# Float32 scratch for the GPSIMD receptance mix (`mix_r`) in the channel-mix stage

A Trainium2 kernel in raw Bass for eight cores, reviewed for correctness before it was run.

## The reference

~~~python
import numpy as np
import jax
import jax.numpy as jnp
def _softmax(x, axis=-1):
    return jax.nn.softmax(x, axis=axis)
def _gelu(x):
    return jax.nn.gelu(x, approximate=True)
def _silu(x):
    return jax.nn.silu(x)
def _sigmoid(x):
    return jax.nn.sigmoid(x)
def _layernorm(x, axis=-1, eps=1e-5):
    m = jnp.mean(x, axis=axis, keepdims=True)
    v = jnp.var(x, axis=axis, keepdims=True)
    return (x - m) / jnp.sqrt(v + eps)
def _scatter_add(tgt, idx, src, axis=0):
    return tgt.at[idx].add(src)
def _segment_sum(src, seg, n):
    return jax.ops.segment_sum(src, seg, n)
kernel_name = 'mk_seq_postln_d1_jaxref_1024_683f3a'
def setup_inputs(seed: int = 0):
    np.random.seed(seed)
    _w = jnp.asarray
    def _L0_attn_setup():
        import jax, jax.numpy as jnp
        import numpy as np
        DIM = 1024
        NUM_HEADS = 16
        NUM_KV_HEADS = 2
        HEAD_DIM = DIM // NUM_HEADS
        REPEATS = NUM_HEADS // NUM_KV_HEADS
        WINDOW = 256
        HALF = WINDOW // 2
        BATCH, SEQ = (2, 2048)
        key = jax.random.key(seed)
        ks = jax.random.split(key, 9)
        sc = 1.0 / np.sqrt(DIM)
        return {'x': jax.random.normal(ks[0], (BATCH, SEQ, DIM), jnp.float32), 'Wq': jax.random.normal(ks[1], (DIM, NUM_HEADS * HEAD_DIM), jnp.float32) * sc, 'bq': jax.random.normal(ks[2], (NUM_HEADS * HEAD_DIM,), jnp.float32) * 0.01, 'Wk': jax.random.normal(ks[3], (DIM, NUM_KV_HEADS * HEAD_DIM), jnp.float32) * sc, 'bk': jax.random.normal(ks[4], (NUM_KV_HEADS * HEAD_DIM,), jnp.float32) * 0.01, 'Wv': jax.random.normal(ks[5], (DIM, NUM_KV_HEADS * HEAD_DIM), jnp.float32) * sc, 'bv': jax.random.normal(ks[6], (NUM_KV_HEADS * HEAD_DIM,), jnp.float32) * 0.01, 'Wo': jax.random.normal(ks[7], (DIM, DIM), jnp.float32) * sc, 'bo': jax.random.normal(ks[8], (DIM,), jnp.float32) * 0.01}
    _L0_attn_in = _L0_attn_setup()
    def _L0_ffn_setup():
        import jax, jax.numpy as jnp
        import numpy as np
        DIM = 1024
        def _reference_tuple_inner(x, W_r, W_k, W_v, mu_r, mu_k):
            B, T, C = x.shape
            x_prev = jnp.concatenate([jnp.zeros((B, 1, C), x.dtype), x[:, :-1, :]], axis=1)
            xr = mu_r * x + (1.0 - mu_r) * x_prev
            xk = mu_k * x + (1.0 - mu_k) * x_prev
            r = jax.nn.sigmoid(jnp.einsum('btc,dc->btd', xr, W_r))
            k = jnp.einsum('btc,dc->btd', xk, W_k)
            k_act = jnp.square(jax.nn.relu(k))
            out = r * jnp.einsum('btc,dc->btd', k_act, W_v)
            new_state = x[:, -1, :]
            return (out, new_state)
        key = jax.random.key(seed)
        ks = jax.random.split(key, 6)
        B, T, C = (8, 2048, DIM)
        x = jax.random.normal(ks[0], (B, T, C), dtype=jnp.float32)
        s = 1.0 / np.sqrt(C)
        W_r = jax.random.uniform(ks[1], (C, C), jnp.float32, -s, s)
        W_k = jax.random.uniform(ks[2], (C, C), jnp.float32, -s, s)
        W_v = jax.random.uniform(ks[3], (C, C), jnp.float32, -s, s)
        mu_r = jax.random.uniform(ks[4], (C,), jnp.float32)
        mu_k = jax.random.uniform(ks[5], (C,), jnp.float32)
        return {'x': x, 'W_r': W_r, 'W_k': W_k, 'W_v': W_v, 'mu_r': mu_r, 'mu_k': mu_k}
    _L0_ffn_in = _L0_ffn_setup()
    _d = {
        "L0_attn_x": _L0_attn_in["x"],
        "L0_attn_Wq": _L0_attn_in["Wq"],
        "L0_attn_bq": _L0_attn_in["bq"],
        "L0_attn_Wk": _L0_attn_in["Wk"],
        "L0_attn_bk": _L0_attn_in["bk"],
        "L0_attn_Wv": _L0_attn_in["Wv"],
        "L0_attn_bv": _L0_attn_in["bv"],
        "L0_attn_Wo": _L0_attn_in["Wo"],
        "L0_attn_bo": _L0_attn_in["bo"],
        "L0_ffn_W_r": _L0_ffn_in["W_r"],
        "L0_ffn_W_k": _L0_ffn_in["W_k"],
        "L0_ffn_W_v": _L0_ffn_in["W_v"],
        "L0_ffn_mu_r": _L0_ffn_in["mu_r"],
        "L0_ffn_mu_k": _L0_ffn_in["mu_k"],
    }
    _x0 = _d["L0_attn_x"]
    _d["L0_attn_x"] = jax.random.normal(jax.random.fold_in(jax.random.key(seed), 1), (4, 4096, 1024), dtype=_x0.dtype)
    del _x0
    return _d
def reference(L0_attn_x, L0_attn_Wq, L0_attn_bq, L0_attn_Wk, L0_attn_bk, L0_attn_Wv, L0_attn_bv, L0_attn_Wo, L0_attn_bo, L0_ffn_W_r, L0_ffn_W_k, L0_ffn_W_v, L0_ffn_mu_r, L0_ffn_mu_k):
    def _L0_attn_ref(x, Wq, bq, Wk, bk, Wv, bv, Wo, bo):
        import jax, jax.numpy as jnp
        import numpy as np
        DIM = 1024
        NUM_HEADS = 16
        NUM_KV_HEADS = 2
        HEAD_DIM = DIM // NUM_HEADS
        REPEATS = NUM_HEADS // NUM_KV_HEADS
        WINDOW = 256
        HALF = WINDOW // 2
        BATCH, SEQ = (2, 2048)
        b, s, _ = x.shape
        q = (x @ Wq + bq).reshape(b, s, NUM_HEADS, HEAD_DIM).transpose(0, 2, 1, 3)
        k = (x @ Wk + bk).reshape(b, s, NUM_KV_HEADS, HEAD_DIM).transpose(0, 2, 1, 3)
        v = (x @ Wv + bv).reshape(b, s, NUM_KV_HEADS, HEAD_DIM).transpose(0, 2, 1, 3)
        kp = jnp.pad(k, ((0, 0), (0, 0), (HALF, HALF), (0, 0)))
        vp = jnp.pad(v, ((0, 0), (0, 0), (HALF, HALF), (0, 0)))
        idx = jnp.arange(s)[:, None] + jnp.arange(WINDOW)[None, :]
        k_win = kp[:, :, idx]
        v_win = vp[:, :, idx]
        qg = q.reshape(b, NUM_KV_HEADS, REPEATS, s, HEAD_DIM)
        scores = jnp.einsum('bgrsd,bgswd->bgrsw', qg, k_win)
        probs = jax.nn.softmax(scores, axis=-1)
        out = jnp.einsum('bgrsw,bgswd->bgrsd', probs, v_win)
        out = out.reshape(b, NUM_HEADS, s, HEAD_DIM).transpose(0, 2, 1, 3).reshape(b, s, DIM)
        return out @ Wo + bo
    def _L0_ffn_ref(x, W_r, W_k, W_v, mu_r, mu_k):
        import jax, jax.numpy as jnp
        import numpy as np
        DIM = 1024
        def _reference_tuple_inner(x, W_r, W_k, W_v, mu_r, mu_k):
            B, T, C = x.shape
            x_prev = jnp.concatenate([jnp.zeros((B, 1, C), x.dtype), x[:, :-1, :]], axis=1)
            xr = mu_r * x + (1.0 - mu_r) * x_prev
            xk = mu_k * x + (1.0 - mu_k) * x_prev
            r = jax.nn.sigmoid(jnp.einsum('btc,dc->btd', xr, W_r))
            k = jnp.einsum('btc,dc->btd', xk, W_k)
            k_act = jnp.square(jax.nn.relu(k))
            out = r * jnp.einsum('btc,dc->btd', k_act, W_v)
            new_state = x[:, -1, :]
            return (out, new_state)
        return _reference_tuple_inner(x, W_r, W_k, W_v, mu_r, mu_k)[0]
    x = L0_attn_x
    x = _layernorm(x + _L0_attn_ref(x, L0_attn_Wq, L0_attn_bq, L0_attn_Wk, L0_attn_bk, L0_attn_Wv, L0_attn_bv, L0_attn_Wo, L0_attn_bo), axis=-1)
    x = _layernorm(x + _L0_ffn_ref(x, L0_ffn_W_r, L0_ffn_W_k, L0_ffn_W_v, L0_ffn_mu_r, L0_ffn_mu_k), axis=-1)
    return x
~~~

## The kernel before

This version passed the check below.

~~~python
import numpy as np
import concourse.bass as bass
import concourse.mybir as mybir
from concourse.bass_utils import run_bass_kernel_spmd
from contextlib import ExitStack
F32 = mybir.dt.float32
BF16 = mybir.dt.bfloat16
AF = mybir.ActivationFunctionType
ALU = mybir.AluOpType
D = 1024
KC = 8
B_ = 4
S = 4096
T = 2048
NT = 17
NB = 33
NKEY = 19
XC = 192 + T + 128
NP = 4 * NB
NH = 8
F0 = 54
FP = 14
NSLOT = F0 + FP * NH + 6
BIG = 1.0e30
XW = (512, 512, 512, 512, 320)
QLO = (128, 0, 0, 0, 0)
QHI = (512, 512, 512, 512, 192)
GSLOT = (None, 4, 20, 32, 44)
BT = 18
def plan_units():
    units, slot_units = [], {n: [] for n in range(-1, NSLOT)}
    def put(n, u):
        slot_units[n].append(len(units))
        units.append(u)
    put(-1, ("K", 0, 0))
    for dc in range(3):
        put(-1, ("q", 0, dc))
    todo = {0: [("q", 0, 3), ("q", 0, 4)], 1: [("q", 0, 5), ("q", 0, 6)], 2: [("q", 0, 7), ("V", 0, 0)]}
    todo.update({3: [("W", 0, 0)], 4: [("W", 0, 1)]})
    for g in range(1, 5):
        free = [n for n in range(GSLOT[g], NSLOT) if n not in (15, 16, 18, 19)]
        us = [("K", g, 0), ("V", g, 0), ("W", g, 0), ("W", g, 1)] + [("q", g, dc) for dc in range(8)]
        for n, u in zip(free, us):
            todo.setdefault(n, []).append(u)
    ffn = [("k", j) for j in range(4)] + [(a, t, nh) for a in "rv" for t in range(2) for nh in range(2)]
    for n in range(NSLOT):
        for u in todo.get(n, ()):
            put(n, u)
        tau, i = divmod(n - 10, 8)
        if 1 <= tau < NT and i in (0, 1):
            put(n, ("o", tau, i))
        if n in (15, 16):
            put(n, ("o", 0, n - 15))
        b, i = divmod(n - 2, 4)
        if 0 <= b < BT and n > 2:
            if n == 3:
                put(n, ("T", 0, 0))
            put(n, ("Tt"[i % 2], b, i // 2))
        h, f = divmod(n - F0, FP)
        if 0 <= h < NH and f < 12:
            u = ffn[f]
            put(n, ("k", h, u[1]) if u[0] == "k" else (u[0], 2 * h + u[1], u[2]))
    return units, slot_units
UNITS, SLOT = plan_units()
INDEX = {u: k for k, u in enumerate(UNITS)}
def plan_rows():
    used, sq1, y, sq2, fin = set(), [], [], [], []
    def place(n):
        while n in used and n < NP:
            n += 1
        used.add(n)
        return n
    tau = r = 0
    while tau < NT or r < 2 * NH:
        first = 17 if tau == 0 else 8 * tau + 12
        second = F0 + FP * (r // 2) + 11 + 2 * (r % 2)
        if r == 2 * NH or (tau < NT and first <= second):
            sq1.append(place(first))
            y.append(place(sq1[-1] + 2))
            tau += 1
        else:
            sq2.append(place(second))
            fin.append(place(sq2[-1] + 2))
            r += 1
    return sq1, y, sq2, fin
SQ1, YOUT, SQ2, FIN = plan_rows()
def plan_y():
    slots = {}
    for tau in range(NT):
        h = max(tau - 1, 0) // 2
        free = F0 + FP * (h - 1) - 9 if h >= 1 else 0
        slots.setdefault(max(YOUT[tau] + 1, free), []).append(tau)
    return slots
YT = plan_y()
BY_ACT = "KVqkrT"
ACT_COUNT, DVE_COUNT = [], []
for _u in UNITS:
    ACT_COUNT.append((ACT_COUNT[-1] if ACT_COUNT else 0) + (_u[0] in BY_ACT))
    DVE_COUNT.append((DVE_COUNT[-1] if DVE_COUNT else 0) + (_u[0] not in BY_ACT))
def build_nc():
    nc = bass.Bass("TRN2", target_bir_lowering=False)
    st = ExitStack()
    def dram(name, shape, kind="ExternalInput"):
        return nc.dram_tensor(name, shape, F32, kind=kind)
    def sb(name, shape, dt=BF16):
        return st.enter_context(nc.sbuf_tensor(name, shape, dt))
    def sem(name):
        return st.enter_context(nc.semaphore(name))
    xt_in = [dram("xt%d" % g, [4, 128, 2, XW[g]]) for g in range(5)]
    xres = dram("xres", [NT * 128, D])
    wq_in = dram("wq", [4, 128, KC, 256])
    wk_in = dram("wk", [128, KC, 128])
    wv_in = dram("wv", [128, KC, 128])
    wo_in = dram("wo", [KC, 128, D])
    wr_in = dram("wr", [KC, 128, D])
    wkf_in = dram("wkf", [KC, 128, D])
    wvf_in = dram("wvf", [KC, 128, D])
    cols_in = dram("cols", [128, 32])
    bo_in = dram("bo", [128, D])
    mask_in = dram("mask", [128, 2, 64])
    ident_in = dram("ident", [128, 256])
    out = dram("out", [T, D], "ExternalOutput")
    bufx = sb("bufx", [128, 2, KC, 512])
    bufq = sb("bufq", [128, KC, D])
    w16k = sb("w16k", [128, KC, 128])
    w16v = sb("w16v", [128, KC, 128])
    w16o = sb("w16o", [128, KC, D])
    w16r = sb("w16r", [128, KC, D])
    w16kf = sb("w16kf", [128, KC, D])
    w16vf = sb("w16vf", [128, KC, D])
    qy = sb("qy", [128, NT, 8, 128])
    k16 = sb("k16", [128, XC])
    vt = sb("vt", [128, 64 + XC + 64])
    v16 = sb("v16", [128, 2, NKEY, 128])
    p16 = sb("p16", [128, 2, 2, 2, 2, 320])
    pt = sb("pt", [128, 2, 2, 2, 5, 128])
    ao = sb("ao", [128, 2, 8, 128])
    zx = sb("zx", [128, 2, D], F32)
    yT = sb("yT", [128, 2, KC, 272])
    zb = sb("zb", [128, 2, D], F32)
    junk = sb("junk", [128, D])
    mask = sb("mask_s", [128, 2, 64])
    ident = sb("ident_s", [128, 256])
    cols = sb("cols_s", [128, 32], F32)
    bkm = sb("bkm", [128, 4], F32)
    nmax = sb("nmax", [128, 4, 2], F32)
    sall = sb("sall", [128, 2, 8], F32)
    rall = sb("rall", [128, 2, 8], F32)
    st1 = sb("st1", [128, 2, 12], F32)
    st2 = sb("st2", [128, 2, 12], F32)
    mhalf = sb("mhalf", [128, 1], F32)
    psc = st.enter_context(nc.psum_tensor("psc", [128, 4, 512], F32))
    po = st.enter_context(nc.psum_tensor("po", [128, 512], F32))
    pm = st.enter_context(nc.psum_tensor("pm", [128, 3, 512], F32))
    pm16 = pm[:, :, :].bitcast(BF16)
    xt = bufx
    krelu = vt[:, 0:1024].rearrange("p (a b) -> p a b", b=512)
    wq = [bufq[:, 2 * j:2 * j + 2, :].rearrange("p a (b c) -> p (a b) c", c=256) for j in range(4)]
    rows64, eye = ident[:, 0:128], ident[:, 128:256]
    qb = qy[:, :, :, :].rearrange("p t a b -> p (t a b)").rearrange("p (s a b) -> p s a b", a=8, b=64)
    xr = [bufx[:, 1 - h, 0:4, :].rearrange("p a (b c) -> p (a b) c", c=256) for h in range(2)]
    xk = [bufx[:, 1 - h, 4:8, :].rearrange("p a (b c) -> p (a b) c", c=256) for h in range(2)]
    kact = [bufq[:, 2 * h:2 * h + 2, :].rearrange("p a (b c) -> p (a b) c", c=256) for h in range(2)]
    th = [bufq[:, 4 + 2 * h:6 + 2 * h, :].bitcast(F32).rearrange("p a b -> p (a b)") for h in range(2)]
    bq_s, bk_s, bv_s = cols[:, 0:8], cols[:, 8:9], cols[:, 9:10]
    m_lo, m_hi = cols[:, 10:11], cols[:, 11:12]
    mur_s, muk_s = cols[:, 12:20], cols[:, 20:28]
    d_cols, d_mask, d_ident = sem("d_cols"), sem("d_mask"), sem("d_ident")
    d_bo = [sem("d_bo%d" % j) for j in range(2)]
    d_wk, d_wv, d_wo = sem("d_wk"), sem("d_wv"), sem("d_wo")
    d_wr, d_wkf, d_wvf = sem("d_wr"), sem("d_wkf"), sem("d_wvf")
    d_wq = [sem("d_wq%d" % j) for j in range(4)]
    d_xt = [sem("d_xt%d" % g) for g in range(5)]
    d_xres = [sem("d_xres%d" % j) for j in range(2)]
    d_out = [sem("d_out%d" % j) for j in range(2)]
    d_pt = [[sem("d_pt%d%d" % (r, j)) for j in range(2)] for r in range(2)]
    d_yT = [sem("d_yT%d" % j) for j in range(2)]
    s_qk, s_mm, s_av, s_lo = sem("s_qk"), sem("s_mm"), sem("s_av"), sem("s_lo")
    s_cst, s_mx, s_rc, s_nm = sem("s_cst"), sem("s_mx"), sem("s_rc"), sem("s_nm")
    s_ed, s_z2, s_pc, s_d, s_xk = sem("s_ed"), sem("s_z2"), sem("s_pc"), sem("s_d"), sem("s_xk")
    s_ka, s_xr = sem("s_ka"), sem("s_xr")
    s_ex, s_ea, s_ao, s_sq1 = sem("s_ex"), sem("s_ea"), sem("s_ao"), sem("s_sq1")
    s_y, s_sq2, s_o = sem("s_y"), sem("s_sq2"), sem("s_o")
    s_p, s_ln1, s_ln2 = sem("s_p"), sem("s_ln1"), sem("s_ln2")
    def key_group(b):
        return min((64 * b + 319) // 512, 4)
    def value_group(b):
        return min((b // 2 + 2 + b % 2) // 4, 4)
    def tensor(e):
        def qk(n):
            b, j = divmod(n, 4)
            if j == 0:
                e.wait_ge(s_ea, ACT_COUNT[INDEX[("K", key_group(b), 0)]])
            if b % 8 == 6 or b == 0:
                e.wait_ge(s_ea, ACT_COUNT[INDEX[("q", (b + 2) // 8, 2 * j + 1)]])
            if n >= 2:
                e.wait_ge(s_ex, n - 1)
            for g in range(2):
                e.matmul(psc[:, 2 * (n % 2) + g, 0:320],
                         qb[64 * g:64 * g + 64, b + 1, 2 * j:2 * j + 2, :],
                         k16[64 * g:64 * g + 64, 64 * b:64 * b + 320],
                         start=True, stop=False)
            for g in range(2):
                edges = psc[:, 2 * (n % 2) + g, 0:320].rearrange("p (c w) -> p c w", w=64)[:, 0:5:4, :]
                mm = e.matmul(edges, rows64[64 * g:64 * g + 64, :], mask[64 * g:64 * g + 64, :, :],
                              start=False, stop=True)
            mm.then_inc(s_qk, 1)
        def unit(u):
            kind, a, b = UNITS[u]
            bank = u % 3
            if u >= 3:
                if UNITS[u - 3][0] in BY_ACT:
                    e.wait_ge(s_ea, ACT_COUNT[u - 3])
                else:
                    e.wait_ge(s_ed, DVE_COUNT[u - 3])
            if kind in "Tt":
                g = "Tt".index(kind)
                if kind == "T":
                    e.wait_ge(s_nm, 2 * a + b + 1)
                src = p16[:, a % 2, b, g, :, :].rearrange("p s w -> p (s w)")
                for c in range(5):
                    mm = e.transpose(pm16[:, bank, 128 * c:128 * c + 128], src[:, 128 * c:128 * c + 128], eye)
            elif kind == "W":
                e.wait_ge(s_ea, ACT_COUNT[INDEX[("V", a, 0)]])
                if a == 0:
                    e.wait_ge(s_cst, 1)
                for c in range(-(-XW[a] // 128)):
                    lo = 512 * a + 64 - 64 * b + 128 * c
                    mm = e.transpose(pm16[:, bank, 128 * c:128 * c + 128], vt[:, lo:lo + 128], eye)
            elif kind in "KV":
                w, w_sem = (w16k, d_wk) if kind == "K" else (w16v, d_wv)
                if kind == "K":
                    e.wait_ge(d_xt[a], 64)
                if a == 0:
                    e.wait_ge(w_sem, 16)
                for kc in range(KC):
                    mm = e.matmul(pm[:, bank, 0:XW[a]], w[:, kc, :], xt[:, a % 2, kc, 0:XW[a]],
                                  start=(kc == 0), stop=(kc == KC - 1))
            elif kind == "q":
                if a == 0 and b % 2 == 0:
                    e.wait_ge(d_wq[b // 2], 16)
                for kc in range(KC):
                    mm = e.matmul(pm[:, bank, 0:QHI[a] - QLO[a]],
                                  wq[b // 2][:, kc, 128 * (b % 2):128 * (b % 2) + 128],
                                  xt[:, a % 2, kc, QLO[a]:QHI[a]],
                                  start=(kc == 0), stop=(kc == KC - 1))
            elif kind == "o":
                if b == 0:
                    e.wait_ge(s_ao, 2 * a + 1)
                if a == 0 and b == 0:
                    e.wait_ge(s_cst, 1)
                if a == 0 and b == 0:
                    e.wait_ge(d_wo, 128)
                for kc in range(KC):
                    mm = e.matmul(pm[:, bank, :], ao[:, a % 2, kc, :], w16o[:, kc, 512 * b:512 * b + 512],
                                  start=(kc == 0), stop=(kc == KC - 1))
            elif kind == "k":
                if b == 0:
                    e.wait_ge(s_xk, 8 * a + 8)
                if a == 0 and b == 0:
                    e.wait_ge(d_wkf, 128)
                for j in range(2):
                    dc = 2 * b + j
                    for kc in range(KC):
                        mm = e.matmul(pm[:, bank, 256 * j:256 * j + 256],
                                      w16kf[:, kc, 128 * dc:128 * dc + 128],
                                      xk[a % 2][:, kc, :],
                                      start=(kc == 0), stop=(kc == KC - 1))
            elif kind == "r":
                if a % 2 == 0 and b == 0:
                    e.wait_ge(s_xr, 8 * (a // 2) + 8)
                if a == 0 and b == 0:
                    e.wait_ge(d_wr, 128)
                for kc in range(KC):
                    mm = e.matmul(pm[:, bank, :],
                                  xr[(a // 2) % 2][:, kc, 128 * (a % 2):128 * (a % 2) + 128],
                                  w16r[:, kc, 512 * b:512 * b + 512],
                                  start=(kc == 0), stop=(kc == KC - 1))
            else:
                if a % 2 == 0 and b == 0:
                    e.wait_ge(s_ka, 4 * (a // 2) + 4)
                if a == 0 and b == 0:
                    e.wait_ge(d_wvf, 128)
                for kc in range(KC):
                    mm = e.matmul(pm[:, bank, :],
                                  kact[(a // 2) % 2][:, kc, 128 * (a % 2):128 * (a % 2) + 128],
                                  w16vf[:, kc, 512 * b:512 * b + 512],
                                  start=(kc == 0), stop=(kc == KC - 1))
            mm.then_inc(s_mm, 1)
        def av(b):
            r, k = b % 2, b // 2
            if b < BT:
                e.wait_ge(s_ea, ACT_COUNT[INDEX[("T", b, 1)]])
                e.wait_ge(s_ed, DVE_COUNT[INDEX[("t", b, 1)]])
            else:
                e.wait_ge(d_pt[r][0], 16 * ((b - BT) // 2 + 1))
                e.wait_ge(d_pt[r][1], 16 * ((b - BT) // 2 + 1))
            e.wait_ge(s_ed, DVE_COUNT[INDEX[("W", value_group(b), 1)]])
            if b >= 1:
                e.wait_ge(s_ao, b)
            even = [(0, 64, 2, k + r + 2), (0, 128, 0, k + r), (0, 128, 1, k + r + 1)]
            odd = [(0, 128, 3, k + 1), (0, 128, 4, k + 2), (64, 128, 2, k)]
            for kind, parts in enumerate((even, odd)):
                for m, (lo, hi, c, vc) in enumerate(parts):
                    if lo == 64:
                        e.wait_ge(s_lo, b + 1)
                    for g in range(2):
                        mm = e.matmul(po[64 * g:64 * g + 64, :].rearrange("p (s k q) -> p k s q", k=2, q=128)[:, kind, :, :],
                                      v16[lo:hi, (b + kind) % 2, vc, 64 * g:64 * g + 64],
                                      pt[lo:hi, r, :, g, c, :],
                                      start=(m == 0), stop=(m == 2),
                                      tile_position=(lo, 64 * g), skip_group_check=True)
                    if hi == 64:
                        mm.then_inc(s_lo, 1)
            mm.then_inc(s_av, 1)
        for u in SLOT[-1]:
            unit(u)
        e.wait_ge(d_mask, 16)
        e.wait_ge(d_ident, 16)
        qk(0)
        for n in range(NSLOT):
            if n < 3:
                for u in SLOT[n]:
                    unit(u)
            if n + 1 < NP:
                qk(n + 1)
            if n >= 3:
                for u in SLOT[n]:
                    unit(u)
            b, i = divmod(n - 7, 4)
            if 0 <= b < NB and i == 0:
                av(b)
    def scalar(e):
        e.add_instruction(mybir.InstLoadActFuncSet(
            name=nc.get_next_instruction_name(), act_func_set_id=0, ins=[], outs=[]))
        def exp_step(n):
            b, j = divmod(n, 4)
            e.wait_ge(s_mx, n + 1)
            if 2 <= b < BT + 2 and j % 2 == 0:
                e.wait_ge(s_mm, INDEX[("t", b - 2, j // 2)] + 1)
            if b >= BT + 2 and j % 2 == 0:
                e.wait_ge(d_pt[b % 2][j // 2], 16 * ((b - BT) // 2))
            for g in range(2):
                a = e.activation(p16[:, b % 2, j // 2, g, j % 2, :], psc[:, 2 * (n % 2) + g, 0:320], AF.Exp,
                                 bias=nmax[:, n % 4, g:g + 1],
                                 accum_out=sall[:, b % 2, 2 * j + g:2 * j + g + 1])
            a.then_inc(s_ex, 1)
        def evac(u):
            kind, a, b = UNITS[u]
            if kind not in BY_ACT:
                return
            src = pm[:, u % 3, :]
            e.wait_ge(s_mm, u + 1)
            if kind == "T":
                if a >= 2:
                    e.wait_ge(s_av, a - 1)
                e.activation(pt[:, a % 2, b, 0, :, :], pm16[:, u % 3, 0:640].rearrange("p (c q) -> p c q", q=128),
                             AF.Copy).then_inc(s_ea, 1)
            elif kind in "KV":
                if a == 0 and kind == "K":
                    e.wait_ge(s_cst, 1)
                if kind == "K":
                    dst = k16[:, 512 * a:512 * a + XW[a]]
                else:
                    dst = vt[:, 64 + 512 * a:64 + 512 * a + XW[a]]
                bias = bk_s if kind == "K" else bv_s
                edge = bkm[:, 0:2] if kind == "K" else bkm[:, 2:4]
                if a == 0:
                    e.activation(dst[:, 0:192], src[:, 0:192], AF.Identity, bias=edge[:, 0:1])
                    e.activation(dst[:, 192:512], src[:, 192:512], AF.Identity,
                                 bias=bias).then_inc(s_ea, 1)
                elif a == 4:
                    e.activation(dst[:, 0:192], src[:, 0:192], AF.Identity, bias=bias)
                    e.activation(dst[:, 192:320], src[:, 192:320], AF.Identity,
                                 bias=edge[:, 1:2]).then_inc(s_ea, 1)
                else:
                    e.activation(dst, src, AF.Identity, bias=bias).then_inc(s_ea, 1)
            elif kind == "q":
                w = QHI[a] - QLO[a]
                b0 = (512 * a + QLO[a] - 128) // 64
                e.activation(qb[:, b0 + 1:b0 + 1 + w // 64, b, :],
                             src[:, 0:w].rearrange("p (t c) -> p t c", c=64),
                             AF.Identity, bias=bq_s[:, b:b + 1]).then_inc(s_ea, 1)
            elif kind == "k":
                if a == 0 and b == 0:
                    e.wait_ge(s_mm, INDEX[("W", 1, 1)] + 1)
                if 4 * a + b >= 2:
                    e.wait_ge(s_ka, 4 * a + b - 1)
                e.activation(krelu[:, b % 2, :], src, AF.Relu).then_inc(s_ea, 1)
            else:
                if a >= 2 and b == 0:
                    e.wait_ge(s_ed, DVE_COUNT[INDEX[("v", a - 2, 1)]])
                e.activation(th[a % 2][:, 512 * b:512 * b + 512], src, AF.Tanh,
                             scale=0.5).then_inc(s_ea, 1)
        def ao_out(b):
            tau, half = divmod(b + 1, 2)
            e.wait_ge(s_av, b + 1)
            if tau >= 2 and half == 0:
                e.wait_ge(s_mm, INDEX[("o", tau - 2, 1)] + 1)
            e.activation(ao[:, tau % 2, :, 64 * half:64 * half + 64],
                         po[:, :].rearrange("p (a q) -> p a q", q=64), AF.Copy).then_inc(s_ao, 1)
        def square(u):
            kind, a, b = UNITS[u]
            if kind != "k":
                return
            e.wait_ge(s_ea, ACT_COUNT[u])
            if a >= 2 and b == 0:
                e.wait_ge(s_mm, INDEX[("v", 2 * (a - 2) + 1, 1)] + 1)
            e.activation(kact[a % 2][:, 2 * b:2 * b + 2, :],
                         krelu[:, b % 2, :].rearrange("p (a b) -> p a b", b=256),
                         AF.Square).then_inc(s_ka, 1)
        def squares_1(tau):
            before = sum(1 for m in SQ2 if m < SQ1[tau])
            e.wait_ge(s_ed, DVE_COUNT[INDEX[("o", tau, 1)]])
            if tau >= 1:
                e.wait_ge(s_sq1, tau)
            if before >= 1:
                e.wait_ge(s_sq2, before)
            if tau >= 2:
                e.wait_ge(s_ln1, tau - 1)
            e.activation(junk[:, :], zx[:, tau % 2, :], AF.Square,
                         accum_out=st1[:, tau % 2, 2:3]).then_inc(s_sq1, 1)
        def rows_y(tau):
            e.wait_ge(s_ln1, tau + 1)
            e.activation(qy[:, tau, :, :].rearrange("p a b -> p (a b)"), zx[:, tau % 2, :],
                         AF.Identity, scale=st1[:, tau % 2, 8:9],
                         bias=st1[:, tau % 2, 9:10]).then_inc(s_y, 1)
        def squares_2(r):
            before = sum(1 for m in SQ1 if m <= SQ2[r])
            e.wait_ge(s_z2, r + 1)
            e.wait_ge(s_sq1, before)
            if r >= 1:
                e.wait_ge(s_sq2, r)
            if r >= 2:
                e.wait_ge(s_ln2, r - 1)
            e.activation(junk[:, :], zb[:, r % 2, :], AF.Square,
                         accum_out=st2[:, r % 2, 2:3]).then_inc(s_sq2, 1)
        def rows_out(r):
            e.wait_ge(s_ln2, r + 1)
            e.activation(zb[:, r % 2, :], zb[:, r % 2, :], AF.Identity,
                         scale=st2[:, r % 2, 8:9], bias=st2[:, r % 2, 9:10]).then_inc(s_o, 1)
        for u in SLOT[-1]:
            evac(u)
        exp_step(0)
        for n in range(NSLOT):
            if n < 3:
                for u in SLOT[n]:
                    evac(u)
            if n + 1 < NP:
                exp_step(n + 1)
            for u in SLOT[n - 1]:
                square(u)
            b, i = divmod(n - 8, 4)
            if 0 <= b < NB and i == 0:
                ao_out(b)
            if n in SQ1:
                squares_1(SQ1.index(n))
            if n in YOUT:
                rows_y(YOUT.index(n))
            if n in SQ2:
                squares_2(SQ2.index(n))
            if n in FIN:
                rows_out(FIN.index(n))
            if n >= 3:
                for u in SLOT[n]:
                    evac(u)
    def vector(e):
        e.memset(vt[:, 0:64], 0.0)
        e.memset(vt[:, 64 + XC:128 + XC], 0.0)
        e.memset(ao[:, 0, :, 0:64], 0.0)
        e.memset(mhalf[:, :], -0.5)
        e.wait_ge(d_cols, 16)
        e.tensor_tensor(bkm[:, 0:1], bk_s, m_lo, ALU.mult)
        e.tensor_tensor(bkm[:, 1:2], bk_s, m_hi, ALU.mult)
        e.tensor_tensor(bkm[:, 2:3], bv_s, m_lo, ALU.mult)
        e.tensor_tensor(bkm[:, 3:4], bv_s, m_hi, ALU.mult).then_inc(s_cst, 1)
        def max_step(n):
            e.wait_ge(s_qk, n + 1)
            e.tensor_reduce(nmax[:, n % 4, :], psc[:, 2 * (n % 2):2 * (n % 2) + 2, 0:320],
                            mybir.AxisListType.X, ALU.max, negate=True).then_inc(s_mx, 1)
        def normalise(b, pair):
            e.wait_ge(s_ex, 4 * b + 2 * pair + 2)
            e.reciprocal(rall[:, b % 2, 4 * pair:4 * pair + 4],
                         sall[:, b % 2, 4 * pair:4 * pair + 4]).then_inc(s_rc, 1)
            e.wait_ge(s_rc, 2 * b + pair + 1)
            for j in range(2):
                for g in range(2):
                    part = p16[:, b % 2, pair, g, j, :]
                    r = 4 * pair + 2 * j + g
                    t = e.tensor_scalar(part, part, rall[:, b % 2, r:r + 1], None, ALU.mult)
            t.then_inc(s_nm, 1)
        def evac(u):
            kind, a, b = UNITS[u]
            if kind in BY_ACT:
                return
            src = pm[:, u % 3, :]
            e.wait_ge(s_mm, u + 1)
            if kind == "t":
                if a >= 2:
                    e.wait_ge(s_av, a - 1)
                e.tensor_copy(pt[:, a % 2, b, 1, :, :],
                              pm16[:, u % 3, 0:640].rearrange("p (c q) -> p c q", q=128)).then_inc(s_ed, 1)
            elif kind == "W":
                chunks = -(-XW[a] // 128)
                e.tensor_copy(v16[:, b, 4 * a:4 * a + chunks, :],
                              pm16[:, u % 3, 0:128 * chunks].rearrange("p (c q) -> p c q", q=128)).then_inc(s_ed, 1)
            elif kind == "o":
                z = zx[:, a % 2, 512 * b:512 * b + 512]
                if b == 0:
                    e.wait_ge(d_xres[a % 2], 16 * (a // 2 + 1))
                    if a >= 2:
                        e.wait_ge(s_ln1, a - 1)
                e.scalar_tensor_tensor(z, src, 1.0, z, ALU.mult, ALU.add,
                                       accum_out=st1[:, a % 2, b:b + 1]).then_inc(s_ed, 1)
            else:
                e.wait_ge(s_ea, ACT_COUNT[INDEX[("r", a, b)]])
                if a >= 2 and b == 0:
                    e.wait_ge(d_out[a % 2], 16 * (a // 2))
                e.scalar_tensor_tensor(zb[:, a % 2, 512 * b:512 * b + 512],
                                       th[a % 2][:, 512 * b:512 * b + 512], 1.0, src,
                                       ALU.add, ALU.mult).then_inc(s_ed, 1)
        def second_sum(r):
            e.wait_ge(s_ed, DVE_COUNT[INDEX[("v", r, 1)]])
            if r >= 2:
                e.wait_ge(s_ln2, r - 1)
            e.scalar_tensor_tensor(zb[:, r % 2, :], zb[:, r % 2, :], 0.5,
                                   qy[:, r + 1, :, :].rearrange("p a b -> p (a b)"),
                                   ALU.mult, ALU.add,
                                   accum_out=st2[:, r % 2, 0:1]).then_inc(s_z2, 1)
        def shift_diff(h):
            par = h % 2
            e.wait_ge(d_yT[par], 16 * (2 * (h // 2) + 2 + par))
            if h == 0:
                e.wait_ge(d_yT[1], 16)
            if h < 2:
                e.wait_ge(s_mm, INDEX[("q", 3 + h, 7)] + 1)
            e.tensor_copy(yT[:, par, :, 15:16], yT[:, 1 - par, :, 271:272]).then_inc(s_pc, 1)
            if h >= 2:
                e.wait_ge(s_mm, INDEX[("r", 2 * (h - 2) + 1, 1)] + 1)
            e.wait_ge(s_pc, h + 1)
            e.tensor_tensor(xr[par][:, :, :], yT[:, par, :, 16:272], yT[:, par, :, 15:271],
                            ALU.subtract).then_inc(s_d, 1)
        def mix_k(h, c):
            par = h % 2
            if c == 0:
                e.wait_ge(s_d, h + 1)
            e.scalar_tensor_tensor(xk[par][:, c, :], xr[par][:, c, :], muk_s[:, c:c + 1],
                                   yT[:, par, c, 15:271], ALU.mult, ALU.add).then_inc(s_xk, 1)
        max_step(0)
        for n in range(NSLOT):
            if n + 1 < NP:
                max_step(n + 1)
            b, i = divmod(n - 1, 4)
            if 0 <= b < NB and i in (0, 2):
                normalise(b, i // 2)
            for u in SLOT[n - 1]:
                if UNITS[u][0] == "v" and UNITS[u][2] == 1:
                    second_sum(UNITS[u][1])
            h, c = divmod(n - F0 + 10, FP)
            if 0 <= h < NH and c < 8:
                if c == 0:
                    shift_diff(h)
                mix_k(h, c)
            for u in SLOT[n]:
                evac(u)
    def gpsimd(e):
        def x_piece(g, j):
            e.dma_start(xt[:, g % 2, 2 * j:2 * j + 2, 0:XW[g]], xt_in[g].ap()[j]).then_inc(d_xt[g], 16)
        def wq_piece(j):
            e.dma_start(wq[j], wq_in.ap()[j]).then_inc(d_wq[j], 16)
        def add_xres(tau):
            e.wait_ge(d_bo[tau % 2], 16 * (tau // 2 + 1))
            e.dma_start(zx[:, tau % 2, :], xres.ap()[128 * tau:128 * tau + 128, :],
                        accum_op=ALU.add).then_inc(d_xres[tau % 2], 16)
        def wo_piece(c):
            e.dma_start(w16o[:, c, :], wo_in.ap()[c]).then_inc(d_wo, 16)
        e.dma_start(w16k[:, :, :], wk_in.ap()).then_inc(d_wk, 16)
        for j in range(4):
            x_piece(0, j)
        e.wait_ge(d_wk, 16)
        wq_piece(0)
        e.dma_start(mask[:, :, :], mask_in.ap()).then_inc(d_mask, 16)
        e.dma_start(ident[:, :], ident_in.ap()).then_inc(d_ident, 16)
        wq_piece(1)
        e.wait_ge(d_xt[0], 64)
        wq_piece(2)
        e.wait_ge(d_wq[0], 16)
        wq_piece(3)
        e.wait_ge(d_wq[1], 16)
        e.dma_start(w16v[:, :, :], wv_in.ap()).then_inc(d_wv, 16)
        for j in range(4):
            x_piece(1, j)
        e.wait_ge(d_wq[2], 16)
        for c in range(2):
            wo_piece(c)
        e.wait_ge(d_wq[3], 16)
        for c in range(2, 5):
            wo_piece(c)
        e.wait_ge(d_xt[1], 64)
        for c in range(5, 8):
            wo_piece(c)
        for j in range(2):
            add_xres(j)
        def small(ins, s=s_p):
            nonlocal n_p
            n_p += 1
            ins.then_inc(s, 1)
            e.wait_ge(s_p, n_p)
        n_p = 0
        def layer_norm(stat, two, masked, done):
            total = stat[:, 0:1]
            if two:
                small(e.tensor_tensor(stat[:, 3:4], stat[:, 0:1], stat[:, 1:2], ALU.add))
                total = stat[:, 3:4]
            small(e.tensor_scalar(stat[:, 4:5], total, -1.0 / D, 0.0, ALU.mult, ALU.add))
            small(e.tensor_tensor(stat[:, 5:6], stat[:, 4:5], stat[:, 4:5], ALU.mult))
            small(e.tensor_scalar(stat[:, 6:7], stat[:, 2:3], 1.0 / D, 1e-5, ALU.mult, ALU.add))
            small(e.tensor_tensor(stat[:, 7:8], stat[:, 6:7], stat[:, 5:6], ALU.subtract))
            if masked:
                small(e.tensor_tensor(stat[:, 10:11], stat[:, 7:8], mhalf[:, :], ALU.pow))
                small(e.tensor_tensor(stat[:, 8:9], stat[:, 10:11], m_lo, ALU.mult))
            else:
                small(e.tensor_tensor(stat[:, 8:9], stat[:, 7:8], mhalf[:, :], ALU.pow))
            e.tensor_tensor(stat[:, 9:10], stat[:, 4:5], stat[:, 8:9], ALU.mult).then_inc(done, 1)
        def mix_r(h, c):
            par = h % 2
            e.wait_ge(s_xk, 8 * h + c + 1)
            small(e.tensor_scalar(xr[par][:, c, :], xr[par][:, c, :], mur_s[:, c:c + 1], None, ALU.mult))
            e.tensor_tensor(xr[par][:, c, :], xr[par][:, c, :], yT[:, par, c, 15:271], ALU.add).then_inc(s_xr, 1)
        e.wait_ge(s_cst, 1)
        for n in range(NSLOT):
            if n - 1 in SQ1:
                tau = SQ1.index(n - 1)
                e.wait_ge(s_sq1, tau + 1)
                layer_norm(st1[:, tau % 2, :], True, tau == 0, s_ln1)
            if n - 6 in YOUT[:NT - 2]:
                add_xres(YOUT.index(n - 6) + 2)
            piece = 3 * (n // 4 - 2) + n % 4 if n >= 8 and n % 4 < 3 else -1
            if 0 <= piece < 36:
                e.wait_ge(s_ex, n)
            if 0 <= piece < 4:
                if piece == 0:
                    e.wait_ge(s_mm, INDEX[("q", 0, 7)] + 1)
                x_piece(2, piece)
            if 4 <= piece < 9:
                e.dma_start(w16kf[:, piece - 4, :], wkf_in.ap()[piece - 4]).then_inc(d_wkf, 16)
            if 9 <= piece < 13:
                if piece == 9:
                    e.wait_ge(s_mm, INDEX[("q", 1, 7)] + 1)
                x_piece(3, piece - 9)
            if 13 <= piece < 16:
                e.dma_start(w16kf[:, piece - 8, :], wkf_in.ap()[piece - 8]).then_inc(d_wkf, 16)
            if 16 <= piece < 19:
                e.dma_start(w16r[:, piece - 16, :], wr_in.ap()[piece - 16]).then_inc(d_wr, 16)
            if 19 <= piece < 23:
                if piece == 19:
                    e.wait_ge(s_mm, INDEX[("q", 2, 7)] + 1)
                x_piece(4, piece - 19)
            if 23 <= piece < 28:
                e.dma_start(w16r[:, piece - 20, :], wr_in.ap()[piece - 20]).then_inc(d_wr, 16)
            if 28 <= piece < 36:
                e.dma_start(w16vf[:, piece - 28, :], wvf_in.ap()[piece - 28]).then_inc(d_wvf, 16)
            h, c = divmod(n - F0 + 6, FP)
            if 0 <= h < NH and c < 8:
                mix_r(h, c)
            if n - 1 in SQ2:
                r = SQ2.index(n - 1)
                e.wait_ge(s_sq2, r + 1)
                layer_norm(st2[:, r % 2, :], False, False, s_ln2)
    def sync(e):
        e.dma_start(cols[:, :], cols_in.ap()).then_inc(d_cols, 16)
        e.wait_ge(d_xt[1], 64)
        for j in range(2):
            e.dma_start(zx[:, j, :], bo_in.ap()).then_inc(d_bo[j], 16)
        def p_transpose(b, pair):
            r = b % 2
            e.wait_ge(s_nm, 2 * b + pair + 1)
            e.wait_ge(s_av, b - 1)
            if b >= BT + 2:
                e.wait_ge(d_pt[r][pair], 16 * ((b - BT) // 2))
            e.dma_start(pt[:, r, pair, :, :, :].rearrange("p g c q -> p (g c) q"),
                        p16[:, r, pair, :, :, :].rearrange("p g s w -> p (g s w)"),
                        transpose=True).then_inc(d_pt[r][pair], 16)
        def y_transpose(tau, par, col, before):
            e.wait_ge(s_y, tau + 1)
            if before >= 1:
                e.wait_ge(d_yT[par], 16 * before)
            e.dma_start(yT[:, par, :, 16 + col:144 + col], qy[:, tau, :, :],
                        transpose=True).then_inc(d_yT[par], 16)
        for n in range(NSLOT):
            b, j = divmod(n - 1, 4)
            if BT <= b < NB and j in (0, 2):
                p_transpose(b, j // 2)
            for tau in YT.get(n, ()):
                if tau == 0:
                    y_transpose(0, 1, 128, 0)
                    continue
                h, half = divmod(tau - 1, 2)
                par = h % 2
                if half == 0 and h >= 1:
                    e.wait_ge(s_pc, h)
                if half == 0 and h >= 2:
                    e.wait_ge(s_xr, 8 * h - 8)
                y_transpose(tau, par, 128 * half, 2 * (h // 2) + par + half)
            if n - 1 in YOUT[:NT - 2]:
                tau = YOUT.index(n - 1)
                e.wait_ge(s_y, tau + 1)
                e.dma_start(zx[:, tau % 2, :], bo_in.ap()).then_inc(d_bo[tau % 2], 16)
            if n - 1 in FIN:
                r = FIN.index(n - 1)
                e.wait_ge(s_o, r + 1)
                if r >= 2:
                    e.wait_ge(d_out[r % 2], 16 * (r // 2))
                e.dma_start(out.ap()[128 * r:128 * r + 128, :], zb[:, r % 2, :]) \
                    .then_inc(d_out[r % 2], 16)
        e.wait_ge(d_out[0], 16 * NH)
        e.wait_ge(d_out[1], 16 * NH)
    with nc.Block() as block:
        @block.sync
        def _(e):
            sync(e)
        @block.gpsimd
        def _(e):
            gpsimd(e)
        @block.tensor
        def _(e):
            tensor(e)
        @block.scalar
        def _(e):
            scalar(e)
        @block.vector
        def _(e):
            vector(e)
    st.close()
    nc.finalize()
    return nc
_NC_CACHE = None
def _get_nc():
    global _NC_CACHE
    if _NC_CACHE is None:
        _NC_CACHE = build_nc()
    return _NC_CACHE
def _by_chunks(w):
    return np.ascontiguousarray(w.reshape(KC, 128, w.shape[1]))
def _rows_first(w):
    n = w.shape[1]
    return np.ascontiguousarray(w.reshape(KC, 128, n).transpose(1, 0, 2))
def _host_inputs(L0_attn_x, L0_attn_Wq, L0_attn_bq, L0_attn_Wk, L0_attn_bk,
                 L0_attn_Wv, L0_attn_bv, L0_attn_Wo, L0_attn_bo,
                 L0_ffn_W_r, L0_ffn_W_k, L0_ffn_W_v, L0_ffn_mu_r, L0_ffn_mu_k):
    x = np.ascontiguousarray(np.asarray(L0_attn_x, dtype=np.float32))
    heads = np.array([h for i in range(8) for h in (i, 8 + i)])
    order = (heads[:, None] * 64 + np.arange(64)[None, :]).reshape(-1)
    wq = _rows_first(np.asarray(L0_attn_Wq, np.float32)[:, order])
    r = np.arange(128)[:, None] % 64
    w = np.arange(64)[None, :]
    mask = np.stack([np.where(w >= r, 0.0, -BIG), np.where(w < r, 0.0, -BIG)], 1).astype(np.float32)
    shared = dict(
        wq=np.ascontiguousarray(wq.reshape(128, KC, 4, 256).transpose(2, 0, 1, 3)),
        wk=_rows_first(np.asarray(L0_attn_Wk, np.float32)),
        wv=_rows_first(np.asarray(L0_attn_Wv, np.float32)),
        wo=_by_chunks(np.asarray(L0_attn_Wo, np.float32)[order, :]),
        wr=_by_chunks(np.asarray(L0_ffn_W_r, np.float32).T),
        wkf=_by_chunks(np.asarray(L0_ffn_W_k, np.float32).T),
        wvf=_by_chunks(np.asarray(L0_ffn_W_v, np.float32).T),
        bo=np.ascontiguousarray(np.tile(np.asarray(L0_attn_bo, np.float32).reshape(1, D), (128, 1))),
        mask=mask,
        ident=np.concatenate([np.tile(np.eye(64, dtype=np.float32), (2, 2)),
                              np.eye(128, dtype=np.float32)], 1),
    )
    bq = np.asarray(L0_attn_bq, np.float32)[order].reshape(8, 128).T
    in_maps = []
    for core in range(8):
        b, h = divmod(core, 2)
        t0 = h * T
        lo = t0 - 192
        xp = np.zeros((XC, D), dtype=np.float32)
        s_lo, s_hi = max(lo, 0), min(lo + XC, S)
        xp[s_lo - lo:s_hi - lo, :] = x[b, s_lo:s_hi, :]
        xT = np.ascontiguousarray(xp.T).reshape(KC, 128, XC).transpose(1, 0, 2)
        cols = np.zeros((128, 32), dtype=np.float32)
        cols[:, 0:8] = bq
        cols[:, 8] = np.asarray(L0_attn_bk, np.float32)
        cols[:, 9] = np.asarray(L0_attn_bv, np.float32)
        cols[:, 10] = 0.0 if h == 0 else 1.0
        cols[:, 11] = 1.0 if h == 0 else 0.0
        cols[:, 12:20] = np.asarray(L0_ffn_mu_r, np.float32).reshape(8, 128).T
        cols[:, 20:28] = np.asarray(L0_ffn_mu_k, np.float32).reshape(8, 128).T
        m = dict(shared)
        for g in range(5):
            xg = xT[:, :, 512 * g:512 * g + XW[g]].reshape(128, 4, 2, XW[g])
            m["xt%d" % g] = np.ascontiguousarray(xg.transpose(1, 0, 2, 3))
        m["xres"] = np.ascontiguousarray(xp[64:64 + NT * 128, :])
        m["cols"] = cols
        in_maps.append(m)
    return in_maps
def kernel(**inputs):
    in_maps = _host_inputs(**inputs)
    nc = _get_nc()
    res = run_bass_kernel_spmd(nc, in_maps, core_ids=list(range(8)))
    full = np.empty((B_, S, D), dtype=np.float32)
    for core in range(8):
        b, h = divmod(core, 2)
        full[b, h * T:(h + 1) * T, :] = np.asarray(res.results[core]["out"])
    return full
~~~

## The change

The receptance mix computes `y_prev + mu_r * (y - y_prev)` on GPSIMD in two instructions. It used to store the product back into the bf16 `xr` tile between them. The change adds a float32 tile `part` of 256 columns, writes the scaled difference there, and has the add read it, so the result is rounded to bf16 only once. The semaphores `s_xk`, `s_p` and `s_xr` keep their counts, and the tile costs 1 KiB per partition.

~~~diff
--- before.py
+++ after.py
@@ -148,8 +148,9 @@
     rall = sb("rall", [128, 2, 8], F32)
     st1 = sb("st1", [128, 2, 12], F32)
     st2 = sb("st2", [128, 2, 12], F32)
     mhalf = sb("mhalf", [128, 1], F32)
+    part = sb("part", [128, 256], F32)
     psc = st.enter_context(nc.psum_tensor("psc", [128, 4, 512], F32))
     po = st.enter_context(nc.psum_tensor("po", [128, 512], F32))
     pm = st.enter_context(nc.psum_tensor("pm", [128, 3, 512], F32))
     pm16 = pm[:, :, :].bitcast(BF16)
@@ -624,10 +625,10 @@
             e.tensor_tensor(stat[:, 9:10], stat[:, 4:5], stat[:, 8:9], ALU.mult).then_inc(done, 1)
         def mix_r(h, c):
             par = h % 2
             e.wait_ge(s_xk, 8 * h + c + 1)
-            small(e.tensor_scalar(xr[par][:, c, :], xr[par][:, c, :], mur_s[:, c:c + 1], None, ALU.mult))
-            e.tensor_tensor(xr[par][:, c, :], xr[par][:, c, :], yT[:, par, c, 15:271], ALU.add).then_inc(s_xr, 1)
+            small(e.tensor_scalar(part[:, :], xr[par][:, c, :], mur_s[:, c:c + 1], None, ALU.mult))
+            e.tensor_tensor(xr[par][:, c, :], part[:, :], yT[:, par, c, 15:271], ALU.add).then_inc(s_xr, 1)
         e.wait_ge(s_cst, 1)
         for n in range(NSLOT):
             if n - 1 in SQ1:
                 tau = SQ1.index(n - 1)
~~~

## The check

The check is the build for the chip, then a run in the instruction-level simulator with its race detector on. The run must end, and the outputs must be finite and agree with the reference within bounds. The ways it can end:

A. it passes
B. a data race: two accesses to the same memory (SBUF, PSUM or DRAM) that nothing orders, a PSUM bank conflict among them
C. a semaphore race: a wait that different increments can meet, or an increment or clear that is not ordered with a wait and can change what the wait sees
D. deadlock or hang: instructions wait on each other for ever, whether the build finds the cycle, the simulator stops, or the run times out
E. NaN or inf turns up in an output or on the way
F. wrong values: finite, but they differ from the reference by more than the check allows
G. a read of memory that was never written or still holds another tile's data, or an access out of bounds
H. the build refuses the kernel: no space, an operand or instruction that the hardware rules do not allow, or a check of the builder such as low-precision accumulation
I. the chip stops the program with an error

## The review, before the run

**Scope.** Only `mix_r` and one allocation change. Each of the 64 trips (h 0..7, c 0..7) runs a `tensor_scalar` that writes `part`, then a `tensor_tensor` that reads it and writes `xr[par][:, c, :]`.

**Read after write on `part`.** `small(...)` attaches `s_p` to the multiply, and GPSIMD waits for `n_p` before the add. Safe.

**Write after write on `part`.** The same wait means each multiply has completed before the next multiply issues. Safe.

**Write after read on `part`.** This is the new hazard.
- The add of trip c increments only `s_xr`, and GPSIMD never waits on `s_xr`.
- Trip c+1 starts with `e.wait_ge(s_xk, 8 * h + c + 2)`. That is raised by `mix_k` on VectorE, which needs `s_d` and nothing from `mix_r`.
- The next `small` multiply then overwrites all 256 columns of the one `part` tile.
- The old code had no such hazard, because each c used its own `xr` slice.

**First instance.** With F0 = 54, `mix_r(0,0)` runs at n = 48 and `mix_r(0,1)` at n = 49. Between them GPSIMD meets piece 31: `e.wait_ge(s_ex, 49)` and a weight DMA. `s_ex` comes from the exponentials, which do not depend on `s_xr`. No layer norm falls there: tau = 5 has SQ1 near 52 and so runs at n = 53, where its `s_p` waits could cover one pair by in-order completion.

**Across h.** `mix_r(h+1,0)` runs at n = F0+14h+8. The second layer norm of h, whose `s_sq2` wait would imply `s_xr` of h, comes no earlier than F0+14h+12. `shift_diff(h+1)` reaches back only to the r units of h-1. Neither of these two gives the pair a semaphore chain through `s_xr`; a first layer norm that falls between the two trips can cover it.

**Does same-engine order suffice?** The passing version suggests it is not relied on.
- `krelu` is written and read on ScalarE alone, yet its Relu has `e.wait_ge(s_ka, 4 * a + b - 1)`. The square's own `s_ea` wait already covers write after write; the `s_ka` wait names the earlier square, as a wait for write after read would.
- `junk` on ScalarE likewise has `s_sq1` and `s_sq2` waits for write after write.
- No unguarded same-engine overwrite was found elsewhere. `rall`, `sall`, `nmax`, `st1` and `st2` are each closed by a chain through another engine.

The Trainium skill's GPSIMD Engine Reference says consecutive Pool instructions are not a barrier between cores. Here both instructions use the same partitions on the same cores, so values would probably survive. A detector that wants a semaphore would still report it. If the detector lets an engine's program order cover write after read, this version passes.

**Checked and found safe.**
- `xr`: the multiply still waits for `mix_k` of the same c, and the add's write is signalled by `s_xr` to the r units.
- `yT` reuse: `y_transpose` still waits `s_xr` at 8h-8.
- Counts: one `s_p` and one `s_xr` per trip, as before.
- Names: `part` inside `normalise` is local and does not shadow the GPSIMD closure.
- Space: the tiles sum to about 209.7 kB, and 1 KiB more gives about 210.7 kB. The Trainium skill's SBUF page gives roughly 208 KiB usable, which is 212,992 bytes.
- Shapes: [128, 256] on all operands. Mixed float32 and bf16 elementwise inputs already occur in the kernel, on VectorE.
- Initialisation: every column of `part` is written before it is read.
- Numerics: one bf16 rounding fewer, so no worse.

**Least trusted place.** The single-slot `part` between the add of one trip and the multiply of the next. Waiting for `s_xr` at 8h+c before the multiply would close it, as would two slots with a wait two trips back.

Chances: A 25, B 69, C 1, D 1, E 0.5, F 1, G 0.5, H 2, I 0.

Forecast: B

## The result

The version failed with a data race.

~~~text
RaceCondition: Single-core race (core 0)
WRITE(part) without proper synchronization with prior op READ(part) which is Pool instruction #103, but this WRITE is only synchronized with Pool instructions through #102.
Prior Instruction I-492 :  PL TensorTensor out=[dt.bfloat16@bufx_set+4096:[[8192, 128], [1, 256]]] in=[dt.float32@part_set:[[256, 128], [1, 256]], dt.bfloat16@yT_set+15:[[4352, 128], [1, 256]]] op=AluOpType.add  update:S[s_xr]++1
Current Instruction I-496 :  PL TensorScalarPtr out=[dt.float32@part_set:[[256, 128], [1, 256]]] in=[dt.bfloat16@bufx_set+4352:[[8192, 128], [1, 256]], dt.float32@cols_s_set+13:[[32, 128], [1, 1]]] op0=AluOpType.mult reverse0=False op1=AluOpType.bypass reverse1=False apply_transpose=False is_tensor_scalar_addr=False is_scalar_tensor_tensor=False is_tensor_tensor_scan=False negate_second_output=False  update:S[s_p]++1
~~~

## The repair

A later version passed the same check. Against the failing version:

~~~diff
--- before.py
+++ after.py
@@ -626,6 +626,8 @@
         def mix_r(h, c):
             par = h % 2
             e.wait_ge(s_xk, 8 * h + c + 1)
+            if 8 * h + c >= 1:
+                e.wait_ge(s_xr, 8 * h + c)
             small(e.tensor_scalar(part[:, :], xr[par][:, c, :], mur_s[:, c:c + 1], None, ALU.mult))
             e.tensor_tensor(xr[par][:, c, :], part[:, :], yT[:, par, c, 15:271], ALU.add).then_inc(s_xr, 1)
         e.wait_ge(s_cst, 1)
~~~

## Why

**The fault.** `part` is one tile of 256 columns, and all 64 trips of `mix_r` use the whole of it. Each trip runs these two lines:

`small(e.tensor_scalar(part[:, :], xr[par][:, c, :], mur_s[:, c:c + 1], None, ALU.mult))`

`e.tensor_tensor(xr[par][:, c, :], part[:, :], yT[:, par, c, 15:271], ALU.add).then_inc(s_xr, 1)`

`small` increments `s_p` on the multiply and waits for it. That orders the write of `part` before its read in the same trip. The add increments only `s_xr`, and nothing in `gpsimd` of the failing version waits on `s_xr`. The next trip's multiply is preceded by `e.wait_ge(s_xk, 8 * h + c + 1)`. VectorE's `mix_k` raises `s_xk`, and within one h its chain does not include the preceding add. So, where no layer norm falls between the two trips, the new write of `part` has no semaphore path from the earlier read: a write after read on one engine.

**Matching the message to the trips.** A row of `bufx` holds 8192 elements, and `xr[0]` is `bufx[:, 1, 0:4, :]`, which starts at 4096.
- The prior instruction writes `bufx_set+4096` and reads `yT_set+15`. That is the add with `par` 0 and c = 0.
- The current instruction reads `bufx_set+4352`, which is 256 columns on, and `cols_s_set+13`, which is column 1 of `mur_s` (columns 12 to 19 of `cols_s`, counted from 0). That is the multiply with c = 1.

The operands fix h as even. In code order the first such pair is `mix_r(0, 0)` at n = 48 and `mix_r(0, 1)` at n = 49, but the message does not state h.

The message says the write is synchronised "only" through Pool instruction #102, while the read is #103. This fits the `s_p` wait: it covers the multiply and stops one instruction short of the add that follows it.

The version before the change had no such overlap. It kept the product in `xr[par][:, c, :]`, a different slice for each c.

**The repair.** It adds two lines before the multiply:

`if 8 * h + c >= 1:`
`e.wait_ge(s_xr, 8 * h + c)`

`s_xr` is incremented only by these adds, once per trip. Before trip (h, c), exactly 8h + c adds have been issued, so the wait is met only when all of them have completed. It covers neighbouring c and also the step from c = 7 of one h to c = 0 of the next. The first trip has no earlier reader and needs no wait. The wait concerns only instructions earlier in the same stream, and those depend on nothing later in it, so it adds no cycle. The later version passed.

The two lines supply the missing order, so the repair is a cure in the program's terms. It does more than quiet the report. The float32 scratch itself remains, and no other line differs.

**Not settled.** The run stopped at one pair, so it does not show which other trips would have been reported. Some trips have a layer norm between the add and the next multiply, and its `s_p` waits might have covered them. Two slots of `part` with a wait two trips back would also order the accesses; not run.

## On a chip

Harm on a chip is unlikely but not shown either way. Both instructions cover the same 128 partitions, and the Trainium skill's GPSIMD Engine Reference says that each core serves its own 16 partitions and starts the next instruction when its share of the last one is finished, so a core should read `part` before it overwrites it. That rests on the page alone; no chip run is shown.

## The review in hindsight

The forecast was B, and the cause given is the one the tool reported. The deciding step was "The add of trip c increments only `s_xr`, and GPSIMD never waits on `s_xr`." The review followed it with the check that `s_xk` comes from `mix_k`, which, for a pair within one h, carries nothing from the earlier trip of `mix_r`. It also named the pair n = 48 and n = 49, and the message's operands agree for c = 0 and c = 1 with an even h.

The remaining doubt was whether program order on one engine would be accepted for a write after read. The review did not settle it and left 25 for a pass, but it leaned on the passing code, where the Relu has an `s_ka` wait on the earlier square. That inference held. The remedy it proposed, waiting for `s_xr` at 8h+c, is the repair that passed.

## What to carry to other kernels

When an in-place update becomes a single scratch tile shared by all trips, check the next trip's write against the last trip's read, and not only the write and read inside one trip. In a kernel with hand-placed semaphores, this race detector also wants that order as a semaphore wait or an explicit drain when both instructions run on GPSIMD. A wait on the producer of the scratch stops one instruction short of its consumer. If the consumer already increments a semaphore that nothing else raises, check whether the next trip's write waits for the count of earlier trips, as the repair here does.
